# A change to a kernel

A Trainium2 kernel in Tile for eight cores. Each change is traced through the code before it is run; then its result is given, and at the end why.

## The inputs

From the reference program:

~~~python
kernel_name = 'mk_prb_d1_jaxref_r8_2f543c'
~~~

The reference program's inputs, by name, type and shape, before any split over the cores:

~~~text
L0_attn_hidden_states: bfloat16 [4, 512, 256]
L0_attn_Wq: bfloat16 [256, 4096]
L0_attn_Wk: bfloat16 [256, 512]
L0_attn_Wv: bfloat16 [256, 512]
L0_attn_Wo: bfloat16 [4096, 256]
L0_attn_q_norm_w: bfloat16 [128]
L0_attn_k_norm_w: bfloat16 [128]
L0_ffn_w_gating: bfloat16 [2, 256, 1024]
L0_ffn_w_linear: bfloat16 [1024, 256]
~~~

## The kernel

This version passes the check below.

~~~python
from contextlib import ExitStack
import ml_dtypes
import numpy as np
import concourse.tile as tile
from concourse import bass, mybir
BF = mybir.dt.bfloat16
F32 = mybir.dt.float32
U16 = mybir.dt.uint16
I32 = mybir.dt.int32
ALU = mybir.AluOpType
ACTF = mybir.ActivationFunctionType
ET = mybir.EngineType
P = 128
NT = 4
EPS_LN = 1e-5
EPS_RMS = 1e-6
GROUP = [list(range(8))]
LAG = 3
def input_shard_spec():
    b = ("core_a", "core_b")
    return {
        "L0_attn_hidden_states": (b, None, None),
        "L0_attn_Wq": (None, "hbm"),
        "L0_attn_Wk": (None, "hbm"),
        "L0_attn_Wv": (None, "hbm"),
        "L0_attn_Wo": ("hbm", None),
        "L0_ffn_w_gating": (None, None, "hbm"),
        "L0_ffn_w_linear": ("hbm", None),
    }
def _rope():
    inv = (1.0 / 1000000.0 ** (np.arange(0, 128, 2, dtype=np.float32) / 128)).astype(np.float32)
    f = np.outer(np.arange(512, dtype=np.float32), inv).astype(np.float32)
    e = np.concatenate([f, f], -1).T
    s = np.sin(e)
    s[:64] *= -1
    return np.ascontiguousarray(np.stack([np.cos(e), s], 1).astype(ml_dtypes.bfloat16))
def kernel(tc: tile.TileContext, ins: dict, outs: list) -> None:
    nc = tc.nc
    out = outs[0]
    hid = ins["L0_attn_hidden_states"]
    V, S, G, T, SP = nc.vector, nc.scalar, nc.gpsimd, nc.tensor, nc.sync
    with ExitStack() as ctx:
        cst = ctx.enter_context(tc.tile_pool(name="cst", bufs=1))
        wk = ctx.enter_context(tc.tile_pool(name="wk", bufs=2))
        psQ = ctx.enter_context(tc.tile_pool(name="psQ", bufs=2, space=bass.MemoryType.PSUM))
        psB = ctx.enter_context(tc.tile_pool(name="psB", bufs=1, space=bass.MemoryType.PSUM))
        psS = ctx.enter_context(tc.tile_pool(name="psS", bufs=2, space=bass.MemoryType.PSUM))
        psO = ctx.enter_context(tc.tile_pool(name="psO", bufs=1, space=bass.MemoryType.PSUM))
        psT = ctx.enter_context(tc.tile_pool(name="psT", bufs=1, space=bass.MemoryType.PSUM))
        def c(shape, dt, name):
            return cst.tile(shape, dt, name=name)
        x_sb = c([P, NT, 256], BF, "x_sb")
        wk_sb = c([P, 2, 256], BF, "wk_sb")
        wv_sb = c([P, 2, 256], BF, "wv_sb")
        rp = c([P, 2, 512], BF, "rp")
        wrow = c([1, 2, 256], BF, "wrow")
        one = c([1, 1], BF, "one")
        wq_sb = c([P, 2, 2048], BF, "wq_sb")
        wg_sb = c([P, 4, 512], BF, "wg_sb")
        wl_sb = c([P, 4, 256], BF, "wl_sb")
        wo_sb = c([P, 16, 256], BF, "wo_sb")
        ident = c([P, P], BF, "ident")
        swp = c([P, P], BF, "swp")
        inv128 = c([P, 1], BF, "inv128")
        wf = c([P, 4], F32, "wf")
        epsc = c([P, 2], F32, "epsc")
        tabs = [c([P, 2, 512], BF, "tab0"), c([P, 2, 512], BF, "tab1")]
        xn32 = c([P, NT, 256], F32, "xn32")
        xnb = c([P, NT, 256], BF, "xnb")
        xm = c([P, NT, 256], BF, "xm")
        xq = c([P, NT, 256], BF, "xq")
        xT = c([P, 2, 512], BF, "xT")
        xqT = c([P, 2, 512], BF, "xqT")
        kf = c([P, 2, 512], BF, "kf")
        rk = c([P, 2, 4], F32, "rk")
        v1 = c([P, NT, 2, 130], BF, "v1")
        wgq = c([P, 4, 512], BF, "wgq")
        wgm = c([P, 4, 512], BF, "wgm")
        wlq = c([P, 1024], BF, "wlq")
        wlm = c([P, 1024], BF, "wlm")
        gl = c([P, 4, 512], BF, "gl")
        ab = c([P, 4, 512], BF, "ab")
        am = c([P, 4, 512], BF, "am")
        act = c([P, 4, 512], BF, "act")
        oT = c([P, 16, 512], BF, "oT")
        recs = c([P, 16, 4], F32, "recs")
        mines = {qt: c([P, 256], BF, f"mine{qt}") for qt in range(NT)}
        recvs = {qt: c([P, 8, 256], BF, f"recv{qt}") for qt in range(NT)}
        rope = nc.inline_tensor(_rope(), name="rope_table")
        def v3(a):
            return a.rearrange("p (j n) -> p j n", j=4)
        units = [dict(kind="k", g=g) for g in range(2)]
        for qt in range(NT - 1, -1, -1):
            for u4 in range(4):
                units.append(dict(kind="q", qt=qt, u4=u4, g=u4 // 2))
        NU = len(units)
        def get(i):
            return units[i] if 0 <= i < NU else None
        def pe_proj(u):
            ps = u["ps"] = psQ.tile([P, 512], F32, name="qps", tag="qps")
            if u["kind"] == "k":
                for k in range(2):
                    T.matmul(ps[:], wk_sb[:, k, u["g"] * P : (u["g"] + 1) * P], xT[:, k, :], start=(k == 0), stop=(k == 1))
            else:
                qt = u["qt"]
                for j in range(4):
                    h = u["u4"] * 4 + j
                    for k in range(2):
                        T.matmul(ps[:, j * P : (j + 1) * P], wq_sb[:, k, h * P : (h + 1) * P], xT[:, k, qt * P : (qt + 1) * P], start=(k == 0), stop=(k == 1))
        def act_evac(u):
            u["qb"] = wk.tile([P, 512], BF, name="qb", bufs=5)
            u["sq"] = wk.tile([P, 512], BF, name="sq", bufs=3)
            u["qs"] = wk.tile([P, 512], BF, name="qs", bufs=5)
            S.copy(out=u["qb"][:], in_=u["ps"][:])
            if u["kind"] == "q":
                S.activation(out=u["sq"][:], in_=u["ps"][:], func=ACTF.Square)
            else:
                G.tensor_tensor(out=u["sq"][:], in0=u["qb"][:], in1=u["qb"][:], op=ALU.mult)
            if u.get("pe_swap"):
                return
            SP.dma_start(out=u["qs"][0:64, :], in_=u["qb"][64:128, :])
            SP.dma_start(out=u["qs"][64:128, :], in_=u["qb"][0:64, :])
        def tab_of(u, i):
            if u["kind"] == "k":
                return v3(tabs[1][:, i, :])
            return tabs[0][:, i, u["qt"] * P : (u["qt"] + 1) * P].unsqueeze(1).to_broadcast([P, 4, P])
        def pe_swap(u):
            u["qs"] = psS.tile([P, 512], F32, name="qsp", tag="s")
            T.matmul(u["qs"][:], swp[:], u["qb"][:], start=True, stop=True)
        def pe_ssq(u):
            pool, tag = (psB, "ss") if u["kind"] == "q" else (psT, "tp")
            u["ss"] = pool.tile([P, 512], F32, name="ss" + u["kind"], tag=tag)
            for j in range(4):
                T.matmul(u["ss"][:, j : j + 1], u["sq"][:, j * P : (j + 1) * P], inv128[:], start=True, stop=True)
        def act_rsqrt(u):
            ln = wk.tile([P, 4], F32, name="ln")
            S.activation(out=ln[:], in_=u["ss"][:, 0:4], func=ACTF.Ln, bias=epsc[:, 0:1])
            if u["kind"] == "k":
                dst = rk[:, u["g"], :]
            else:
                u["rq"] = wk.tile([P, 4], BF, name="rq")
                dst = u["rq"][:]
            S.activation(out=dst, in_=ln[:], func=ACTF.Exp, scale=-0.5)
        def pe_bcast(u):
            for j in range(4):
                T.matmul(u["ss"][:, j * P : (j + 1) * P], u["rq"][:, j : j + 1].to_broadcast([P, P]), ident[:], start=True, stop=True)
        def dve_t(u):
            u["t"] = wk.tile([P, 512], BF, name="rt", bufs=4)
            V.tensor_tensor(out=v3(u["t"][:]), in0=v3(u["qb"][:]), in1=tab_of(u, 0), op=ALU.mult)
        def pool_u(u, eng=None):
            u["u"] = wk.tile([P, 512], BF, name="ru", bufs=3)
            (eng or G).tensor_tensor(out=v3(u["u"][:]), in0=v3(u["qs"][:]), in1=tab_of(u, 1), op=ALU.mult)
        def dve_fin(u):
            if u["kind"] == "k":
                V.tensor_tensor(out=kf[:, u["g"], :], in0=u["t"][:], in1=u["u"][:], op=ALU.add)
                return
            V.tensor_tensor(out=u["t"][:], in0=u["t"][:], in1=u["u"][:], op=ALU.add)
            u["qf"] = wk.tile([P, 512], BF, name="qf", bufs=3)
            V.tensor_tensor(out=u["qf"][:], in0=u["t"][:], in1=u["ss"][:], op=ALU.mult)
        def pe_s(u, kt):
            s = psS.tile([P, 512], F32, name="s", tag="s")
            u.setdefault("s", {})[kt] = s
            T.matmul(s[:], kf[:, u["g"], kt * P : (kt + 1) * P], u["qf"][:], start=True, stop=True)
        def act_exp(u, kt):
            pt = wk.tile([P, 512], BF, name=f"pt{kt}", tag=f"pt{kt}", bufs=3)
            u.setdefault("pt", {})[kt] = pt
            S.activation(out=pt[:], in_=u["s"][kt][:], func=ACTF.Exp, scale=rk[:, u["g"], kt : kt + 1])
        def pool_mask(u):
            pt = u["pt"][u["qt"]]
            G.affine_select(out=pt[:], in_=pt[:], compare_op=ALU.is_ge, fill=0.0, base=0, pattern=[[0, 4], [1, P]], channel_multiplier=-1)
        def pe_pv(u, b):
            if b == 0:
                u["o"] = psO.tile([P, 2, 512], F32, name="o", tag="o")
            qt = u["qt"]
            kts = kt_order(qt)[1:] + [qt]
            for j in (2 * b, 2 * b + 1):
                for i, kt in enumerate(kts):
                    T.matmul(u["o"][:, b, (j % 2) * 129 : (j % 2) * 129 + 129], u["pt"][kt][:, j * P : (j + 1) * P], v1[:, kt, u["g"], 0:129], start=(i == 0), stop=(i == qt))
        def kt_order(qt):
            return [qt] + list(range(qt))
        def dve_norm(u):
            ov = u["o"][:, :, 0:258].rearrange("p b (j e) -> p b j e", j=2)
            rec = recs[:, u["qt"] * 4 + u["u4"], :].rearrange("p (b j o) -> p b j o", b=2, o=1)
            V.reciprocal(out=rec, in_=ov[:, :, :, 128:129])
            u["on"] = wk.tile([P, 512], BF, name="on", bufs=3)
            V.tensor_tensor(out=u["on"][:].rearrange("p (b j d) -> p b j d", b=2, j=2), in0=ov[:, :, :, 0:128], in1=rec.to_broadcast([P, 2, 2, 128]), op=ALU.mult)
        def pe_tr(u):
            u["tp"] = psT.tile([P, 4, P], BF, name="tpo", tag="tp")
            for j in range(4):
                T.transpose(u["tp"][:, j, :], u["on"][:, j * P : (j + 1) * P], ident[:])
        def dve_ot(u):
            V.tensor_copy(out=oT[:, u["u4"] * 4 : u["u4"] * 4 + 4, u["qt"] * P : (u["qt"] + 1) * P], in_=u["tp"][:])
        def y_out(qt):
            y = psT.tile([P, 256], F32, name="y", tag="tp")
            for m in range(4):
                T.matmul(y[:], act[:, m, qt * P : (qt + 1) * P], wlq[:, m * 256 : (m + 1) * 256], start=(m == 0), stop=False)
            for h in range(16):
                T.matmul(y[:], oT[:, h, qt * P : (qt + 1) * P], wo_sb[:, h, :], start=False, stop=(h == 15))
            V.scalar_tensor_tensor(out=mines[qt][:], in0=x_sb[:, qt, :], scalar=0.5, in1=y[:], op0=ALU.mult, op1=ALU.add)
        def e4m3_m(m, src):
            V.tensor_scalar(m.bitcast(U16), src.bitcast(U16), 0x7F80, None, ALU.bitwise_and)
            V.tensor_scalar(m, m, 2.0**-6, 24.0, ALU.max, ALU.mult)
        def e4m3_r(dst, src, m):
            V.tensor_tensor(out=dst, in0=src, in1=m, op=ALU.add)
            V.tensor_tensor(out=dst, in0=dst, in1=m, op=ALU.subtract)
        def quant(dst, src, m):
            e4m3_m(m, src)
            e4m3_r(dst, src, m)
        def quant_x(t):
            e4m3_m(xm[:, t, :], xnb[:, t, :])
            e4m3_r(xq[:, t, :], xn32[:, t, :], xm[:, t, :])
        def xq_tr(t):
            tp = psT.tile([P, 2, P], BF, name="tpx", tag="tp")
            for k in range(2):
                T.transpose(tp[:, k, :], xq[:, t, k * P : (k + 1) * P], ident[:])
            V.tensor_copy(out=xqT[:, :, t * P : (t + 1) * P], in_=tp[:])
        def ffn():
            S.preload_act_table_set("gelu_apprx_tanh_and_others")
            for mp in range(2):
                up = psO.tile([P, 2, 512], F32, name="up", tag="o")
                gps = []
                for mm in range(2):
                    m = mp * 2 + mm
                    gp = psS.tile([P, 512], F32, name="gp", tag="s")
                    for k in range(2):
                        T.matmul(gp[:], wgq[:, k, m * P : (m + 1) * P], xqT[:, k, :], start=(k == 0), stop=(k == 1))
                    S.activation(out=gl[:, m, :], in_=gp[:], func=ACTF.Gelu_apprx_tanh)
                for mm in range(2):
                    m = mp * 2 + mm
                    for k in range(2):
                        T.matmul(up[:, mm, :], wgq[:, 2 + k, m * P : (m + 1) * P], xqT[:, k, :], start=(k == 0), stop=(k == 1))
                    V.tensor_tensor(out=ab[:, m, :], in0=gl[:, m, :], in1=up[:, mm, :], op=ALU.mult)
            S.preload_act_table_set("natural_log_exp_and_others")
        with tc.manual_schedule(engines={ET.PE, ET.Activation, ET.DVE, ET.Pool, ET.SP}):
            xv = hid[0].rearrange("(t p) f -> p t f", p=P)
            wqv = ins["L0_attn_Wq"][:, :].rearrange("(c p) n -> p c n", p=P)
            SP.dma_start(out=x_sb[:, 0:2, :], in_=xv[:, 0:2, :])
            S.dma_start(out=x_sb[:, 2:4, :], in_=xv[:, 2:4, :])
            SP.dma_start(out=wk_sb[:], in_=ins["L0_attn_Wk"][:, :].rearrange("(c p) n -> p c n", p=P))
            for i, nm in enumerate(("L0_attn_q_norm_w", "L0_attn_k_norm_w")):
                w = ins[nm][:].rearrange("(o r d) -> o r d", o=1, r=1).to_broadcast([1, 2, P])
                S.dma_start(out=wrow[:, i, :].rearrange("o (r d) -> o r d", r=2), in_=w)
            S.preload_act_table_set("natural_log_exp_and_others")
            SP.dma_start(out=rp[:], in_=rope[:, :, :])
            for u4 in range(4):
                SP.dma_start(out=wq_sb[:, :, u4 * 512 : (u4 + 1) * 512], in_=wqv[:, :, u4 * 512 : (u4 + 1) * 512])
                if u4 == 0:
                    SP.dma_start(out=wv_sb[:], in_=ins["L0_attn_Wv"][:, :].rearrange("(c p) n -> p c n", p=P))
                if u4 == 1:
                    SP.dma_start(out=wg_sb[:], in_=ins["L0_ffn_w_gating"][:, :, :].rearrange("g (c p) n -> p (g c) n", p=P))
            V.memset(epsc[:, 0:1], EPS_RMS)
            V.memset(epsc[:, 1:2], EPS_LN)
            V.memset(one[:], 1.0)
            G.memset(ident[:], 0.0)
            G.affine_select(out=ident[:], in_=ident[:], compare_op=ALU.not_equal, fill=1.0, base=0, pattern=[[-1, P]], channel_multiplier=1)
            G.memset(inv128[:], 1.0 / 128.0)
            G.memset(v1[:, :, :, 128:130], 1.0)
            G.dma_start(out=wl_sb[:], in_=ins["L0_ffn_w_linear"][:, :].rearrange("(c p) n -> p c n", p=P))
            G.dma_start(out=wo_sb[:], in_=ins["L0_attn_Wo"][:, :].rearrange("(h p) n -> p h n", p=P))
            V.tensor_copy(out=swp[:, 0:64], in_=ident[:, 64:128])
            V.tensor_copy(out=swp[:, 64:128], in_=ident[:, 0:64])
            mv = c([P, NT, 2], F32, "mv")
            rs = c([P, NT], F32, "rs")
            rl = c([P, NT], F32, "rl")
            nmr = c([P, NT], F32, "nmr")
            sts = [wk.tile([P, 6], F32, name="st", bufs=4) for t in range(NT)]
            for t in range(NT):
                V.bn_stats(out=sts[t][:], in_=x_sb[:, t, :])
            for t in range(NT):
                V.bn_aggr(out=mv[:, t, :], in_=sts[t][:])
            S.activation(out=rl[:], in_=mv[:, :, 1], func=ACTF.Ln, bias=epsc[:, 1:2])
            S.activation(out=rs[:], in_=rl[:], func=ACTF.Exp, scale=-0.5)
            wps = psT.tile([P, 512], F32, name="wps", tag="tp")
            for i in range(2):
                for j in range(2):
                    T.matmul(wps[:, 2 * i + j : 2 * i + j + 1], wrow[:, i, 64 * j : 64 * j + P], one[:], start=True, stop=True)
            V.tensor_copy(out=wf[:, 0:2], in_=wps[:, 0:2])
            V.tensor_scalar(wf[:, 2:4], wps[:, 2:4], 128.0**-0.5, None, ALU.mult)
            V.scalar_tensor_tensor(out=nmr[:], in0=mv[:, :, 0], scalar=-1.0, in1=rs[:], op0=ALU.mult, op1=ALU.mult)
            for t in range(NT):
                V.tensor_scalar(xnb[:, t, :], x_sb[:, t, :], rs[:, t : t + 1], nmr[:, t : t + 1], ALU.mult, ALU.add)
            for j in range(2):
                S.activation(out=tabs[1][:, j, :], in_=rp[:, j, :], func=ACTF.Copy, scale=wf[:, 2 + j : 3 + j])
                G.tensor_scalar(tabs[0][:, j, :], rp[:, j, :], wf[:, j : j + 1], None, ALU.mult)
            for t, (pool, tag) in enumerate(((psT, "tp"), (psS, "s"), (psS, "s"), (psB, "ss"))):
                tp = pool.tile([P, 2, P], BF, name="tpx", tag=tag)
                for k in range(2):
                    T.transpose(tp[:, k, :], xnb[:, t, k * P : (k + 1) * P], ident[:])
                if t % 2 == 0:
                    V.tensor_copy(out=xT[:, :, t * P : (t + 1) * P], in_=tp[:])
                else:
                    S.copy(out=xT[:, :, t * P : (t + 1) * P], in_=tp[:])
            K0, K1, Q0, Q1, Q2 = units[:5]
            K0["pe_swap"] = Q0["pe_swap"] = True
            pe_proj(K0)
            pe_proj(Q0)
            act_evac(K0)
            act_evac(Q0)
            pe_swap(K0)
            dve_t(K0)
            pool_u(K0, V)
            dve_fin(K0)
            pe_proj(Q1)
            pe_swap(Q0)
            pe_ssq(Q0)
            act_rsqrt(Q0)
            dve_t(Q0)
            pool_u(Q0, V)
            pe_bcast(Q0)
            dve_fin(Q0)
            pe_ssq(K0)
            act_rsqrt(K0)
            act_evac(Q1)
            dve_t(Q1)
            vp = psO.tile([P, 2, 512], F32, name="vp", tag="o")
            for kt in range(4):
                for k in range(2):
                    T.matmul(vp[:, kt // 2, (kt % 2) * 256 : (kt % 2) * 256 + 256], xT[:, k, kt * P : (kt + 1) * P], wv_sb[:, k, :], start=(k == 0), stop=(k == 1))
            pe_proj(K1)
            pe_ssq(Q1)
            pe_proj(Q2)
            act_evac(K1)
            act_evac(Q2)
            for half in range(2):
                V.tensor_copy(out=v1[:, half * 2 : half * 2 + 2, :, 0:128], in_=vp[:, half, :].rearrange("p (t g d) -> p t g d", t=2, g=2))
            dve_t(K1)
            dve_t(Q2)
            def k1_rest():
                pool_u(K1, V)
                dve_fin(K1)
            def xn_f32(t):
                G.tensor_scalar(xn32[:, t, :], x_sb[:, t, :], rs[:, t : t + 1], nmr[:, t : t + 1], ALU.mult, ALU.add)
            bg = {}
            bg[0] = [k1_rest]
            bg[1] = [lambda: quant(wgq[:, 0, :], wg_sb[:, 0, :], wgm[:, 0, :])]
            bg[2] = [lambda: quant(wgq[:, 1, :], wg_sb[:, 1, :], wgm[:, 1, :])]
            bg[3] = [lambda: quant(wgq[:, 2, :], wg_sb[:, 2, :], wgm[:, 2, :])]
            bg[4] = [lambda: quant(wgq[:, 3, :], wg_sb[:, 3, :], wgm[:, 3, :])]
            bg[5] = [lambda t=t: quant_x(t) for t in range(2)]
            bg[6] = [lambda t=t: quant_x(t) for t in range(2, 4)]
            bg[8] = [lambda m=m: quant(act[:, m, :], ab[:, m, :], am[:, m, :]) for m in range(2)]
            bg[9] = [lambda m=m: quant(act[:, m, :], ab[:, m, :], am[:, m, :]) for m in range(2, 4)]
            bg[10] = [lambda: quant(wlq[:], wl_sb[:].rearrange("p a n -> p (a n)"), wlm[:])]
            xq_at = 6
            ffn_at = 7
            y_at = {10: 3, 11: 2, 13: 1, 17: 0}
            NQ = NU - 2
            for n in range(NQ + 3):
                u = get(n + 2) if n < NQ else None
                uA = get(n + 2 + LAG) if n + 2 + LAG < NU else None
                uR = get(n + 4) if n + 4 < NU else None
                uB = get(n + 3) if n + 3 < NU else None
                uD = get(n + 1) if n + 1 >= 2 and n + 1 < NU else None
                uE = get(n) if n >= 2 and n < NU else None
                if uB:
                    act_rsqrt(uB)
                    pool_u(uB)
                kts = kt_order(u["qt"]) if u else []
                for kt in kts[:2]:
                    pe_s(u, kt)
                    act_exp(u, kt)
                    if kt == u["qt"]:
                        pool_mask(u)
                if n < 4:
                    xn_f32(n)
                if uA:
                    pe_proj(uA)
                    act_evac(uA)
                if uE:
                    pe_tr(uE)
                    dve_ot(uE)
                if n == 0:
                    pe_ssq(K1)
                    act_rsqrt(K1)
                if uB:
                    pe_bcast(uB)
                    dve_fin(uB)
                if uA:
                    dve_t(uA)
                for kt in kts[2:3]:
                    pe_s(u, kt)
                    act_exp(u, kt)
                for f in bg.get(n, []):
                    f()
                if uD:
                    pe_pv(uD, 0)
                for kt in kts[3:]:
                    pe_s(u, kt)
                    act_exp(u, kt)
                if uD:
                    pe_pv(uD, 1)
                    dve_norm(uD)
                if uR:
                    pe_ssq(uR)
                if n == xq_at:
                    for t in range(NT):
                        xq_tr(t)
                if n == ffn_at:
                    ffn()
                if n in y_at:
                    y_out(y_at[n])
        order = [3, 2, 1, 0]
        with tc.collective(replica_groups=GROUP, shared_outs=[recvs[q][:] for q in order], sems=4) as cc:
            for i, qt in enumerate(order):
                cc.remote_dma_broadcast_einops(recvs[qt][:], mines[qt][:], remote_sem=cc.sems[i], repeat="R p f -> S p R f")
            for i, qt in enumerate(order):
                cc.wait_inc(cc.sems[i], 16, acquire=[recvs[qt][:]])
        for qt in order:
            rv = recvs[qt][:].rearrange("p (b two) f -> p b two f", two=2)
            fin = wk.tile([P, 4, 256], BF, name="fin")
            V.tensor_tensor(out=fin[:], in0=rv[:, :, 0, :], in1=rv[:, :, 1, :], op=ALU.add)
            SP.dma_start(out=out[:, qt * P : (qt + 1) * P, :].rearrange("b p f -> p b f"), in_=fin[:])
~~~

## The check

Each version is built for the chip and then run in the instruction-level simulator with its race detector on. The run must end, and the outputs must be finite and agree with the reference within bounds. A version can fail by a data race, a semaphore race, a deadlock, NaN or inf, wrong values, a read of memory that it has not written, or a refusal by the build. The simulator fills memory that was never written with NaN and refuses most reads of bytes that still belong to an earlier tile. Tile gives a tile its slot at its first write; tiles of one tag take their slots in the order in which the code first writes them, while other ready work may be reordered; a deadlock over slots is found when the kernel is built.

## Change 1, to the kernel above

~~~diff
--- before.py
+++ after.py
@@ -209,27 +209,28 @@
         def quant_x(t):
             e4m3_m(xm[:, t, :], xnb[:, t, :])
             e4m3_r(xq[:, t, :], xn32[:, t, :], xm[:, t, :])
-        def xq_tr(t):
-            tp = psT.tile([P, 2, P], BF, name="tpx", tag="tp")
-            for k in range(2):
-                T.transpose(tp[:, k, :], xq[:, t, k * P : (k + 1) * P], ident[:])
-            V.tensor_copy(out=xqT[:, :, t * P : (t + 1) * P], in_=tp[:])
+        def xq_tr():
+            tp = psT.tile([P, NT, 2, P], BF, name="tpq", tag="tp")
+            for t in range(NT):
+                for k in range(2):
+                    T.transpose(tp[:, t, k, :], xq[:, t, k * P : (k + 1) * P], ident[:])
+            V.tensor_copy(out=xqT[:].rearrange("p k (t q) -> p t k q", t=NT), in_=tp[:])
         def ffn():
             S.preload_act_table_set("gelu_apprx_tanh_and_others")
+            go = psO.tile([P, 2, 512], F32, name="go", tag="o")
             for mp in range(2):
-                up = psO.tile([P, 2, 512], F32, name="up", tag="o")
-                gps = []
                 for mm in range(2):
                     m = mp * 2 + mm
-                    gp = psS.tile([P, 512], F32, name="gp", tag="s")
+                    gp = psS.tile([P, 512], F32, name="gp", tag="s")[:] if mp == 0 else go[:, mm, :]
                     for k in range(2):
-                        T.matmul(gp[:], wgq[:, k, m * P : (m + 1) * P], xqT[:, k, :], start=(k == 0), stop=(k == 1))
-                    S.activation(out=gl[:, m, :], in_=gp[:], func=ACTF.Gelu_apprx_tanh)
+                        T.matmul(gp, wgq[:, k, m * P : (m + 1) * P], xqT[:, k, :], start=(k == 0), stop=(k == 1))
+                    S.activation(out=gl[:, m, :], in_=gp, func=ACTF.Gelu_apprx_tanh)
                 for mm in range(2):
                     m = mp * 2 + mm
+                    up = psQ.tile([P, 512], F32, name="up", tag="qps")
                     for k in range(2):
-                        T.matmul(up[:, mm, :], wgq[:, 2 + k, m * P : (m + 1) * P], xqT[:, k, :], start=(k == 0), stop=(k == 1))
-                    V.tensor_tensor(out=ab[:, m, :], in0=gl[:, m, :], in1=up[:, mm, :], op=ALU.mult)
+                        T.matmul(up[:], wgq[:, 2 + k, m * P : (m + 1) * P], xqT[:, k, :], start=(k == 0), stop=(k == 1))
+                    V.tensor_tensor(out=ab[:, m, :], in0=gl[:, m, :], in1=up[:], op=ALU.mult)
             S.preload_act_table_set("natural_log_exp_and_others")
         with tc.manual_schedule(engines={ET.PE, ET.Activation, ET.DVE, ET.Pool, ET.SP}):
             xv = hid[0].rearrange("(t p) f -> p t f", p=P)
@@ -332,18 +333,16 @@
                 G.tensor_scalar(xn32[:, t, :], x_sb[:, t, :], rs[:, t : t + 1], nmr[:, t : t + 1], ALU.mult, ALU.add)
             bg = {}
             bg[0] = [k1_rest]
-            bg[1] = [lambda: quant(wgq[:, 0, :], wg_sb[:, 0, :], wgm[:, 0, :])]
-            bg[2] = [lambda: quant(wgq[:, 1, :], wg_sb[:, 1, :], wgm[:, 1, :])]
-            bg[3] = [lambda: quant(wgq[:, 2, :], wg_sb[:, 2, :], wgm[:, 2, :])]
-            bg[4] = [lambda: quant(wgq[:, 3, :], wg_sb[:, 3, :], wgm[:, 3, :])]
-            bg[5] = [lambda t=t: quant_x(t) for t in range(2)]
-            bg[6] = [lambda t=t: quant_x(t) for t in range(2, 4)]
-            bg[8] = [lambda m=m: quant(act[:, m, :], ab[:, m, :], am[:, m, :]) for m in range(2)]
-            bg[9] = [lambda m=m: quant(act[:, m, :], ab[:, m, :], am[:, m, :]) for m in range(2, 4)]
-            bg[10] = [lambda: quant(wlq[:], wl_sb[:].rearrange("p a n -> p (a n)"), wlm[:])]
-            xq_at = 6
+            for i in range(4):
+                bg[1 + i] = [lambda t=i: quant_x(t)]
+                bg[2 + i] = bg.get(2 + i, []) + [lambda i=i: quant(wgq[:, i, :], wg_sb[:, i, :], wgm[:, i, :])]
+                bg[8 + i] = [lambda m=i: quant(act[:, m, :], ab[:, m, :], am[:, m, :])]
+            for i in range(2):
+                f2 = wl_sb[:].rearrange("p a n -> p (a n)")
+                bg.setdefault(8 + i, []).append(lambda i=i: quant(wlq[:, i * 512 : i * 512 + 512], f2[:, i * 512 : i * 512 + 512], wlm[:, i * 512 : i * 512 + 512]))
+            xq_at = 5
             ffn_at = 7
-            y_at = {10: 3, 11: 2, 13: 1, 17: 0}
+            y_at = {12: 3, 13: 2, 14: 1, 17: 0}
             NQ = NU - 2
             for n in range(NQ + 3):
                 u = get(n + 2) if n < NQ else None
@@ -366,9 +365,6 @@
                 if uA:
                     pe_proj(uA)
                     act_evac(uA)
-                if uE:
-                    pe_tr(uE)
-                    dve_ot(uE)
                 if n == 0:
                     pe_ssq(K1)
                     act_rsqrt(K1)
@@ -380,21 +376,27 @@
                 for kt in kts[2:3]:
                     pe_s(u, kt)
                     act_exp(u, kt)
-                for f in bg.get(n, []):
-                    f()
                 if uD:
                     pe_pv(uD, 0)
+                if uE:
+                    pe_tr(uE)
+                    dve_ot(uE)
                 for kt in kts[3:]:
                     pe_s(u, kt)
                     act_exp(u, kt)
+                if n < 1:
+                    for f in bg.get(n, []):
+                        f()
                 if uD:
                     pe_pv(uD, 1)
                     dve_norm(uD)
+                if n >= 1:
+                    for f in bg.get(n, []):
+                        f()
                 if uR:
                     pe_ssq(uR)
                 if n == xq_at:
-                    for t in range(NT):
-                        xq_tr(t)
+                    xq_tr()
                 if n == ffn_at:
                     ffn()
                 if n in y_at:
~~~

### Trace

1. Hunks, in diff order.
 a. `xq_tr()` now takes no index. It writes one tile `tpq` [P, 4, 2, 128] BF in psT, tag "tp", and a single V copy moves it into `xqT`.
 b. `ffn()`: one `go` in psO, tag "o", holds gates m=2,3. Gates m=0,1 stay in psS, tag "s". Each `up` becomes a one-bank psQ tile, tag "qps".
 c. The `bg` table is filled by loops. Its entries cover `quant_x`, `wgq`, `act` and `wlq`.
 d. `xq_at` goes from 6 to 5. `y_at` moves to 12, 13, 14 and 17.
 e. `pe_tr(uE)`/`dve_ot(uE)` move to after `pe_pv(uD, 0)`.
 f. `bg` runs before `pe_pv(uD, 1)` at n=0, and after `dve_norm(uD)` from n=1 on.

2. Hunk a, size. 4*2*128 elements of 2 bytes make 2048 bytes per partition, exactly one bank, so psT's single slot holds it. The eight transposes write disjoint 256-byte pieces, unit step and even length. The PSUM page of the Trainium skill says that a PE transpose of 2-byte elements overwrites and never accumulates, so the bank clearing by later transposes loses no data.

3. Hunk a, copy. The output view is `xqT[:].rearrange("p k (t q) -> p t k q", t=NT)`, shape [P,4,2,128], and `tp[:]` has the same shape. Element (t,k,q) goes to xqT[k, t*128+q], which is where the old per-t copy put it. VectorE reads PSUM and writes SBUF, which is legal.

4. Hunk b, banks. psQ has 2, psB 1, psS 2, psO 2, psT 1: eight in all, unchanged. `go` [P,2,512] F32 is 4 KiB, two banks, the size of `o` and `vp`. Each gate or up matmul has 512 fp32 columns, so it fills one bank. Each k pair starts with `start=(k == 0)` in a bank of its own.

5. Hunk b, slots. Question: can the move of `up` to "qps" close a cycle?
 At n=7 the last projection is `uA = get(12)`, and its `act_evac` reads come earlier on ScalarE than the Gelu calls.
 PE order is gp0, gp1, up0, up1, go0, go1, up2, up3. up0 and up1 wait for old evacuations only. go waits for `dve_norm(uD)` of unit 8, written earlier in the same trip. up2 waits for VectorE's product of m=0, which needs Gelu 0 and up0, both earlier. ScalarE's Gelu 2 waits only for go0.
 No edge points backwards, so no cycle. VectorE's product takes `gl` from SBUF and one PSUM input, which is legal.

6. Hunk b, sources. The gate matmuls read `wgq[:, k, m * P : (m + 1) * P]` for k=0,1, and the up matmuls read `wgq[:, 2 + k, ...]`. So `ffn()` needs all four chunks of `wgq` written by n=7. The only writer of `wgq` is `quant(wgq[:, i, :], ...)` inside `bg`, so the table must be run by hand.

7. Hunk c, the first loop. The first statement of the body is a plain assignment, `bg[1 + i] = [lambda t=i: quant_x(t)]`. The second is `bg[2 + i] = bg.get(2 + i, []) + [... quant(wgq[:, i, :] ...)]`.
 i=0: bg[1] = [quant_x(0)]; bg[2] = [wgq 0]; bg[8] = [act 0].
 i=1: bg[2] = [quant_x(1)], which replaces [wgq 0]; bg[3] = [wgq 1]; bg[9] = [act 1].
 i=2: bg[3] = [quant_x(2)], which replaces [wgq 1]; bg[4] = [wgq 2].
 i=3: bg[4] = [quant_x(3)], which replaces [wgq 2]; bg[5] = [wgq 3].
 Final table: 1..4 hold quant_x(0..3) alone, and 5 holds wgq 3 alone. The `bg.get` guard protects a list that does not exist yet at that key; the later trip's assignment then discards it. Chunks 0, 1 and 2 of `wgq` are never written.

8. Could another line write those bytes? `wgq` is `c([P, 4, 512], BF, "wgq")` in the bufs=1 pool "cst", under its own name. It gets no memset and no DMA: the gating load goes to `wg_sb`. The removed lines bg[1], bg[2] and bg[3] were the former writers of chunks 0, 1 and 2. The tile itself does get a slot, through the write of chunk 3 at n=5, so the bytes exist but hold nothing the kernel put there. Followed to the first reader: at n=7, gp0's first matmul, k=0, has `wgq[:, 0, 0:128]` as stationary operand. That is a read of never-written SBUF, filled with NaN in the simulator, on every schedule and every core.

9. Remaining entries of the table. act 0..3 sit at n=8..11 and the two `wlq` halves at 8 and 9, appended by `setdefault`, so nothing is lost there. The lambdas bind `i` by default argument. `y_out(3)` at n=12 follows all of them.

10. Hunk d. quant_x(t) runs at n=t+1, after `xn_f32(t)` at n=t, so all four rows of `xq` are ready before `xq_tr` at n=5. For y: qt=3 uses units 2..5, transposed by n=5; qt=2 units 6..9 by n=9 (y at 13); qt=1 units 10..13 by n=13 (y at 14); qt=0 units 14..17, the last at n=17 ahead of `y_out(0)` in that trip. `oT` is complete each time.

11. Hunks e and f. `pe_pv(uD, 0)` needs the "o" slot that `dve_norm(uE)` freed in the previous trip, and `pe_tr(uE)` reads `u["on"]` from that same call. The "tp" slot is freed by `dve_ot`, by `y_out`'s VectorE read, or at n=0 by `act_rsqrt(K1)`. At n=0 `uD` and `uE` are None, and `k1_rest` still precedes every use of `kf` for g=1, whose first reader is unit 4 at n=2. No cycle and no missing writer here.

12. Weighing. The slot moves, shapes and later `bg` entries close. The overwritten entries of step 7 are certain and schedule-independent, and no build-time fault traced above precedes them. NaN would also spread through `gl`, `ab`, `act` and y to the output, but that is the consequence; the first event is the matmul's read of `wgq` chunk 0, which nothing wrote. The forecast is a failure by a read of never-written memory, with NaN as the near alternative for how it is reported.

Verdict before the run: it reads memory that it has not written, or goes out of bounds (chance of passing: 2 in 100).

### Result

The version read memory that it had not written, or went out of bounds.

~~~text
concourse.bass_interp.WorkerFailure: Worker process crashed during simulation: 1 (exit code 1), 2 (exit code 1), 3 (exit code 1), 4 (exit code 1), 5 (exit code 1), 6 (exit code 1), 7 (exit code 1), 8 (exit code 1)
Worker 1 raised RuntimeError: Attempt to read data for sbuf tensor wgq_141 (id: 32) accessed memory that's uninitialized
(The other workers' errors are in this exception's `raised`, and on stderr.)
~~~

## Trying a fix

Step 7 found this: `bg[1 + i] = ...` discards the `wgq` quantizations of chunks 0, 1 and 2. The message, raised by worker 1, names sbuf tensor `wgq_141` (id: 32), the tile of step 8. The second loop's `setdefault` form, used on the faulty line, keeps both entries.

~~~diff
--- before.py
+++ after.py
@@ -335,5 +335,5 @@
             bg[0] = [k1_rest]
             for i in range(4):
-                bg[1 + i] = [lambda t=i: quant_x(t)]
+                bg.setdefault(1 + i, []).append(lambda t=i: quant_x(t))
                 bg[2 + i] = bg.get(2 + i, []) + [lambda i=i: quant(wgq[:, i, :], wg_sb[:, i, :], wgm[:, i, :])]
                 bg[8 + i] = [lambda m=i: quant(act[:, m, :], ab[:, m, :], am[:, m, :])]
~~~

The table now holds quant_x(0..3) at 1..4 and `wgq` chunks 0..3 at 2..5, so all four are written before `ffn()` at n=7. The `act` and `wlq` entries at 8..11 are untouched. Each restored pair runs on VectorE with inputs already issued and takes no PSUM slot, so no new cycle appears. The remaining risk is a fault in the moved `up`, `go` or transpose tiles that the early read hid; their traced order looks sound. Chance of passing: 93 in 100.

The patched version passed the check.

The run confirms the cure in the simulator; the patched version was not run on a chip. The `wgq` writes return before the gate matmuls read them, with no order added beyond the jobs' own. Nothing of the change is given up. In trips 2 to 4 the chunk job now stands ahead of `quant_x`. The list concatenation already on the `bg[2 + i]` line would serve as well.

## Why change 1 failed

The deciding rule is ordinary Python assignment: storing under a key that exists replaces its list, whatever guard built it. The checker adds its rule against most reads of memory never written, this matmul's among them. Before the change each chunk job had a key of its own, so no entry could displace another. A chip would be harmed too (not run): three of four weight chunks would be whatever SBUF held, giving wrong outputs.

The trace in hindsight. The forecast was right, and for the right cause. Step 7 decided it by running the loop by hand, and step 8 closed off any other writer. Both hold on a recount. Step 11 lists the slot holders incompletely. The copy in `xq_tr` at n=5 also frees the "tp" slot, for `pe_tr` at n=6. The "o" slot that `pe_pv(uD, 0)` takes comes from the copies of `vp` at n=1 and from the Gelu reads of `go` at n=8, not from `dve_norm`. These releases are all written earlier than the writes that wait for them, so its finding of no cycle stands. The result settles the doubt of step 12 about the report: the simulator refused the read itself, before any NaN check. The patched version keeps the slot, copy and order changes of steps 2 to 5, 10 and 11, so its pass bears them out together in the simulator. No second fault showed.

To carry over. When separate schedule entries are folded into a loop that fills a dictionary at overlapping keys such as 1+i and 2+i, write out the final table and check that every former writer is still in it.
